# A change to a kernel

A Trainium2 kernel in raw Bass. Each change is traced through the code before it is run; then its result is given, and at the end why.

## The inputs

From the reference program:

~~~python
kernel_name = 'mk_xattn_ffn_d2_seqx_r4_0dbe17'
~~~

The reference program's inputs, by name, type and shape:

~~~text
x: float32 [8, 256, 512]
ctx_2048: float32 [8, 256, 512]
mask_SxS2_bc0: bool [256, 256]
mask_BxS2_bk0: bool [8, 256]
L0_xattn_Wq: float32 [512, 512]
L0_xattn_bq: float32 [512]
L0_xattn_Wk: float32 [128, 512]
L0_xattn_bk: float32 [128]
L0_xattn_Wv: float32 [128, 512]
L0_xattn_bv: float32 [128]
L0_xattn_Wo: float32 [512, 512]
L0_xattn_bo: float32 [512]
L0_ffn_w1: float32 [2048, 512]
L0_ffn_g1: float32 [512]
L0_ffn_w2: float32 [2048, 512]
L0_ffn_g2: float32 [512]
L0_ffn_w3: float32 [512, 2048]
L0_ffn_g3: float32 [2048]
L1_xattn_gamma: float32 []
L1_ffn_w_gate_up: float32 [4096, 512]
L1_ffn_w_down: float32 [512, 2048]
~~~

## The kernel

This version passes the check below. Parts that the changes do not touch are left out, as marked.

~~~python
from contextlib import ExitStack
from itertools import islice
import concourse.bass as bass
from concourse import mybir
ALU = mybir.AluOpType
ACT = mybir.ActivationFunctionType
AX = mybir.AxisListType
F32 = mybir.dt.float32
BF16 = mybir.dt.bfloat16
U8 = mybir.dt.uint8
P = 128
BATCH, SEQ, D = 8, 256, 512
TOKENS = BATCH * SEQ
DC = D // P
ST = SEQ // P
HEADS, GROUPS, HD = 32, 8, 16
SHARE = HEADS // GROUPS
KV = GROUPS * HD
FF = 2048
FC = FF // P
HEADS1 = 8
HD1 = SEQ // HEADS1
# ... lines 23 to 26 left out
DMA = 16
# ... lines 28 to 33 left out
R_ONES = 96
def need(engine, semaphore, value):
    if isinstance(value, int) and value <= 0:
        return
    engine.wait_ge(semaphore, value)
def hold(engine, semaphore, value, engine_steps):
    need(engine, semaphore, value)
    if not isinstance(value, int):
        engine.sem_inc(engine_steps, 1)
class Chain:
    def __init__(self, engine, semaphore, base=0, steps=None):
        self.engine, self.semaphore, self.base, self.steps, self.count = engine, semaphore, base, steps, 0
# ... lines 46 to 49 left out
def build_masked_attention(nc, io, keep, x_in, x_out):
    PARTS = (("wq", D), ("wk", KV), ("wv", KV), ("wo", D))
    ORDER = ("wk", "wv", "wq", "wo")
    W = sum(DC * n for _, n in PARTS)
# ... lines 54 to 59 left out
    with ExitStack() as ctx:
        sb = lambda name, shape, dt: ctx.enter_context(nc.sbuf_tensor(name, shape, dt))
        ones_row = sb("ones_row", [P, P], BF16)
        xz = sb("a_xz", [P, ST, D], F32)
        xr = sb("a_xr", [P, ST, D], F32)
        bn = sb("a_bn", [P, ST, 6], F32)
        mv = sb("a_mv", [P, ST, 2], F32)
        ve = sb("a_ve", [P, ST], F32)
        rstd = sb("a_rstd", [P, ST], F32)
        nmr = sb("a_shift", [P, ST], F32)
# ... lines 70 to 73 left out
        c_lo = sb("a_ctx_lo", [P, DC, SEQ], BF16)
# ... lines 75 to 82 left out
        pr = sb("a_probs", [P, 4, SHARE, SEQ], F32)
        rec = sb("a_recip", [P, 2, SEQ], F32)
# ... lines 85 to 103 left out
        OS = ctx.enter_context(nc.psum_tensor("a_psOS", [P, 2, 2, SEQ], F32))
# ... lines 105 to 112 left out
        stacked = [s["stacked0"], s["stacked1"]]
        stage = keep["w123t"][:].rearrange("p j n -> p (j n)").bitcast(F32)[:, 0:W]
# ... lines 115 to 129 left out
        def _(sp):
            def inputs(n):
                need(sp, s["zt_done"], n)
                sp.dma_start(xz[:], x_in[n * SEQ:(n + 1) * SEQ, :].rearrange("(t p) d -> p t d", p=P))\
                    .then_inc(s["xz_loaded"], DMA)
                need(sp, s["ctx_split"], 2 * n)
                sp.dma_start(cf[:], io["ctx_t"][:, n * SEQ:(n + 1) * SEQ].rearrange("(c p) t -> p c t", p=P))\
                    .then_inc(s["ctx_loaded"], DMA)
            def stack(n):
                par = n % 2
# ... lines 140 to 208 left out
        def _(pool):
# ... lines 210 to 218 left out
            def inputs(n):
                pool.wait_ge(s["ctx_loaded"], (n + 1) * DMA)
                need(pool, s["kv_proj"], n)
                g.tensor_copy(c_hi[:], cf[:]).then_inc(s["ctx_split"], 1)
                pool.wait_ge(s["ctx_split"], 2 * n + 1)
                g.tensor_tensor(c_lo[:], cf[:], c_hi[:], ALU.subtract).then_inc(s["ctx_split"], 1)
# ... lines 225 to 227 left out
                g.tensor_scalar(ve[:], mv[:, :, 1], LN_EPS, None, ALU.add).then_inc(s["rstd_done"], 1)
                pool.wait_ge(s["rstd_done"], 2 * n + 1)
                g.tensor_tensor(rstd[:], ve[:], keep["half"][:, 0:ST], ALU.pow).then_inc(s["rstd_done"], 1)
# ... lines 231 to 258 left out
        def _(act):
# ... lines 260 to 307 left out
            def piece(r):
                act.wait_ge(s["tern_loaded"], (r + 1) * DMA)
                for j in range(3):
# ... lines 311 to 313 left out
                    else:
                        act.activation(tern[:, r % 2, j, :], tern[:, r % 2, j, :], ACT.Tanh,
                                       scale=keep["inv_mean"][:, j:j + 1]).then_inc(s["tanh_done"], 1)
                load_piece(r + 1)
            def exponentials(b, e):
                g = e // 2
                need(act, s["pv_done"], GROUPS * b + g - 1)
                for jj in range(2):
                    u = 2 * e + jj
                    act.wait_ge(s["score_units"], 4 * GROUPS * b + u + 1)
                    act.activation(pr[:, e % 4, :, jj * P:(jj + 1) * P].rearrange("p r (a i) -> p a r i", a=2),
                                   B[:, u % 2, :].rearrange("p (a r i) -> p a r i", a=2, r=SHARE), ACT.Exp,
                                   scale=HD ** -0.5).then_inc(s["exp_done"], 1)
            def attend(b):
                for g in range(GROUPS):
                    exponentials(b, 2 * g)
                    exponentials(b, 2 * g + 1)
                    if g in PIECE_AT:
                        piece(piece_at(b, g))
                    if g == 5 and b + 2 < BATCH:
                        normalise(b + 2)
                    if g in (3, 5, 7):
                        out_high(b, (g - 3) // 2)
# ... lines 337 to 357 left out
        def _(dve):
            v = nc.vector
            def inputs(n):
                dve.wait_ge(s["xz_loaded"], (n + 1) * DMA)
                need(dve, s["shift_done"], ST * n)
                need(dve, s["z_ready"], ST * n)
                for t in range(ST):
                    v.bn_stats(bn[:, t, :], xz[:, t, :]).then_inc(s["bn_done"], 1)
                for t in range(ST):
                    dve.wait_ge(s["bn_done"], ST * n + t + 1)
                    v.bn_aggr(mv[:, t, :], bn[:, t, :]).then_inc(s["mv_done"], 1)
# ... lines 369 to 373 left out
            def reciprocals(b, c, half):
                dve.wait_ge(s["pv_done"], GROUPS * b + 2 * c + 2)
                need(dve, s["o_norm"], DC * b + c - 1)
                part_of = slice(half * P, (half + 1) * P)
                v.reciprocal(rec[:, c % 2, part_of], OS[:, c % 2, 1, part_of]).then_inc(s["recip_done"], 1)
# ... lines 379 to 424 left out
                        v.tensor_tensor(xr[:, t, :], X[:, 2 + t, :], xr[:, t, :], ALU.add).then_inc(s["x_updated"], 1)
# ... lines 426 to 437 left out
                v.tensor_copy(m2[:, 0], fixm[:]).then_inc(s["m_split"], 1)
                dve.wait_ge(s["m_split"], 2 * n + 1)
                v.tensor_tensor(m2[:, 1], fixm[:], m2[:, 0], ALU.subtract).then_inc(s["m_split"], 1)
            def attend(b):
                more = b + 1 < BATCH
                for g in range(GROUPS):
                    if more:
                        for u in range(sum(MAXES[:g]), sum(MAXES[:g + 1])):
                            reduce_unit(b + 1, u)
                    if g in (2, 4, 6):
                        c = g // 2 - 1
                        reciprocals(b, c, 0)
                        reciprocals(b, c, 1)
                        normalise(b, c)
                    if g == 4 and b + 2 < BATCH:
                        inputs(b + 2)
                    if g in (3, 5, 7):
                        out_low(b, (g - 3) // 2)
                    r = piece_at(b, g - 1)
                    if r is not None and r >= ROUNDS:
                        for j in range(3):
                            dve.wait_ge(s["tanh_done"], 3 * (r - ROUNDS) + j + 1)
                            v.tensor_scalar(keep["w123t"][:, j, (r - ROUNDS) * TU:(r - ROUNDS + 1) * TU], tern[:, r % 2, j, :],
                                            ROUND, ROUND, ALU.add, ALU.subtract).then_inc(s["tern_used"], 1)
                if more:
                    split_max(b + 1)
                if b == TOTAL_AT:
                    dve.wait_ge(s["tern_used"], 3 * ROUNDS)
                    v.tensor_reduce(tot[:], part[:].rearrange("p r j -> p j r"), AX.X, ALU.add).then_inc(s["total_in"], 1)
                    dve.wait_ge(s["total_done"], 1)
                    v.tensor_scalar(sc[:, 0, :], TOT, 1.0 / (D * FF), None, ALU.mult).then_inc(s["total_read"], 1)
# ... lines 469 to 494 left out
            ones = ones_row[R_ONES:P].rearrange("p (o n) -> p o n", o=1).broadcast_to([P - R_ONES, HEADS * SEQ // P, P])
# ... lines 496 to 527 left out
        def _(pe):
# ... lines 529 to 597 left out
            def max_unit(n, u):
                par, grp = n % 2, u // 2
# ... lines 600 to 614 left out
            def score_unit(b, e, jj):
                par, grp, kt, u = b % 2, e // 2, e % 2, 2 * e + jj
# ... lines 617 to 623 left out
            def weigh(b, grp):
                par, c = b % 2, grp // 2
# ... lines 626 to 639 left out
            def attend(b):
                pe.wait_ge(s["shift_loaded"], (b + 1) * DMA)
                for kt in range(2):
                    for jj in range(2):
                        score_unit(b, kt, jj)
                for g in range(GROUPS):
                    units = list(range(sum(MAXES[:g]), sum(MAXES[:g + 1]))) if b + 1 < BATCH else []
                    if g + 1 < GROUPS:
                        score_unit(b, 2 * g + 2, 0)
                        score_unit(b, 2 * g + 2, 1)
                    for u in units:
                        max_unit(b + 1, u)
                    if g + 1 < GROUPS:
                        score_unit(b, 2 * g + 3, 0)
                        score_unit(b, 2 * g + 3, 1)
                    weigh(b, g)
# ... lines 656 to 664 left out
def build_ternary_ffn(nc, io, keep, x_in, x_out):
    NT = TOKENS // P
    NF = FF // 512
    with ExitStack() as ctx:
        sb = lambda name, shape, dt: ctx.enter_context(nc.sbuf_tensor(name, shape, dt))
        xz = sb("b_xz", [P, D], F32)
# ... lines 671 to 673 left out
        bn = sb("b_bn", [P, 6], F32)
        mv = sb("b_mv", [P, 2], F32)
# ... lines 676 to 757 left out
                ch.link(g.tensor_tensor(sc[:, 1:2], sc[:, 0:1], keep["half"][:, 0:1], ALU.pow))
# ... lines 759 to 761 left out
                ch.link(g.tensor_tensor(sc[:, 5:6], sc[:, 4:5], keep["half"][:, 0:1], ALU.pow))
# ... lines 763 to 784 left out
                ch.link(g.tensor_tensor(sc3[:, 1:2], sc3[:, 0:1], keep["half"][:, 0:1], ALU.pow))
# ... lines 786 to 796 left out
        def _(act):
# ... lines 798 to 800 left out
            def step(t, before, ahead):
# ... lines 802 to 806 left out
                if before:
# ... lines 808 to 810 left out
                    act.activation(hm[:], u3[:].rearrange("p n d -> p (n d)"), ACT.Identity, scale=k3[:],
                                   bias=keep["round"][:]).then_inc(s["h_rounded"], 1)
# ... lines 813 to 822 left out
                if before:
                    act.wait_ge(s["th_done"], t)
                    act.activation(hqt[:, 0:FC // 2], TH[:, 0], ACT.Copy).then_inc(s["hqt_act"], 1)
# ... lines 826 to 829 left out
        def _(dve):
            v = nc.vector
            def prepare(t):
                dve.wait_ge(s["xz_loaded"], (t + 1) * DMA)
                hold(dve, s["kx_done"], t, s["steps"])
                v.bn_stats(bn[:], xz[:]).then_inc(s["bn_done"], 1)
                hold(dve, s["bn_done"], t + 1, s["steps"])
                v.bn_aggr(mv[:], bn[:]).then_inc(s["mv_done"], 1)
                dve.wait_ge(s["mv_done"], t + 1)
                for j in range(2):
                    v.scalar_tensor_tensor(out=u[:, j, :], in0=xz[:], scalar=mv[:, 0:1], in1=g12[:, j, :],
                                           op0=ALU.subtract, op1=ALU.mult).then_inc(s["u_done"], 1)
# ... lines 842 to 855 left out
            def step(t, before, ahead):
# ... lines 857 to 861 left out
                def gate(n):
# ... lines 863 to 866 left out
                    v.scalar_tensor_tensor(out=h[:, n, :], in0=V[:, n % 2, :], scalar=dqx_now[:, 1:2],
                                           in1=silu[:, n % 2, :], op0=ALU.mult, op1=ALU.mult).then_inc(s["h_done"], 1)
# ... lines 869 to 874 left out
                if before:
# ... lines 876 to 880 left out
                    v.tensor_scalar(hq[:], hm[:], ROUND, 127.0, ALU.subtract, ALU.min).then_inc(s["hq_done"], 1)
# ... lines 882 to 902 left out
                if before:
                    dve.wait_ge(s["d_done"], t)
                    dve.wait_ge(s["xr_loaded"], t * DMA)
                    dve.wait_ge(s["dq3_taken"], t)
                    v.scalar_tensor_tensor(out=xr[:], in0=DN[:], scalar=dq3_now[:], in1=xr[:], op0=ALU.mult,
                                           op1=ALU.add).then_inc(s["x_updated"], 1)
# ... lines 909 to 952 left out
def build_sequence_attention(nc, io, keep, x_in, x_out):
    QT = D // P
    MQ = 4 * QT
    EG = 2 * QT
    WU = 3 * DC * FF // BATCH
    WP = 3
    with ExitStack() as ctx:
        sb = lambda name, shape, dt: ctx.enter_context(nc.sbuf_tensor(name, shape, dt))
        xz = sb("c_xz", [P, ST, D], F32)
        z = sb("c_z", [P, ST, D], F32)
        xr = sb("c_xr", [P, ST, D], F32)
        z_hi = sb("c_z_hi", [P, ST, D], BF16)
        z_lo = sb("c_z_lo", [P, ST, D], BF16)
        cn = sb("c_ctx", [P, ST, D], F32)
        c_hi = sb("c_ctx_hi", [P, ST, D], BF16)
        c_lo = sb("c_ctx_lo", [P, ST, D], BF16)
        bn = sb("c_bn", [P, ST, 6], F32)
# ... lines 970 to 975 stand in the diff
        ks = [sb(f"c_ks{i}", [P, HEADS1, D], BF16) for i in range(2)]
        pr = sb("c_probs", [P, 2, 4, D], F32)
# ... lines 978 to 1031 stand in the diff
                                     io[scratch][half].rearrange("(h p) d -> p h d", p=HD1)[:, 4 * quad:4 * quad + 4])\
                            .then_inc(stacked[quad], DMA)
                if quad:
# ... lines 1035 to 1049 stand in the diff
                sp.dma_start(gamma[:], io["gamma"].rearrange("(o n) -> o n", o=1).broadcast_to([P, 1]))\
                    .then_inc(s["gamma_loaded"], DMA)
                loads(0)
                loads(1)
                halves_out(0)
                stack(0, 0, 0)
                stack(0, 0, 1)
                shift_out(0, 0)
                shift_in(0, 0, 0)
                halves_out(1)
                stack(1, 1, 0)
            def attend(b, par, n, m):
                if n is not None:
                    stack(n, 1 - par, 1)
# ... lines 1064 to 1079 stand in the diff
                    halves_out(m)
                    stack(m, par, 0)
            run(sp, first, attend)
            store(BATCH - 1)
            sp.wait_ge(s["stored"], BATCH * DMA)
        @block.gpsimd
        def _(pool):
            g = nc.gpsimd
            def context(n):
                need(pool, s["k_out"], n * 2 * DMA)
# ... lines 1090 to 1099 stand in the diff
                g.tensor_tensor(z_lo[:], z[:], z_hi[:], ALU.subtract).then_inc(s["z_lo"], 1)
            def first():
                for i in range(2):
                    g.memset(ks[i][K1:K1 + 2], 1.0).then_inc(s["init"], 1)
                pool.wait_ge(s["init"], 2)
                for n in range(2):
                    inputs(n)
# ... lines 1107 to 1130 stand in the diff
            def context(n):
# ... lines 1132 to 1141 stand in the diff
                act.activation(z_hi[:], z[:], ACT.Copy).then_inc(s["z_hi"], 1)
            def copy_shift(n, quad):
                act.wait_ge(s["mt_done"], 2 * n + quad + 1)
                need(act, s["mt_out"], (2 * n + quad) * DMA)
                act.activation(m_t[:], A[0:2 * MQ, 0, :].bitcast(BF16)[:, 0:P], ACT.Copy).then_inc(s["mt_copied"], 1)
            def exponentials(b, e, shifted=None):
                for j in range(4):
                    if j == 2 and shifted:
                        copy_shift(*shifted)
                    act.wait_ge(s["score_units"], 2 * MQ * b + 4 * e + j + 1)
                    if j == 0:
# ... lines 1153 to 1162 stand in the diff
            def attend(b, par, n, m):
                for e in range(1, EG):
                    if e == 1:
                        exponentials(b, e, (b, 1))
                    elif e == QT + 1 and n is not None:
# ... lines 1168 to 1200 stand in the diff
                    v.tensor_reduce(negm[:, u:u + 1], A[:, u % 2, :], AX.X, ALU.max, negate=True)\
                        .then_inc(s["max_done"], 1)
            def split_max(n, quad):
                dve.wait_ge(s["max_done"], MQ * (2 * n + quad + 1))
                need(dve, s["mt_done"], 2 * n + quad)
# ... lines 1206 to 1254 stand in the diff
            def maximum(n, par, quad, u):
                at = MQ * (2 * n + quad)
                if u == 0:
                    pe.wait_ge(stacked[quad], (n + 1) * 6 * DMA)
                    need(pe, s["mt_copied"], 2 * n + quad)
                need(pe, s["max_done"], at + u - 1)
                head = 4 * quad + u // QT
# ... lines 1262 to 1268 stand in the diff
                if e % QT == 0 and j == 0:
                    pe.wait_ge(s["shift_loaded"], (2 * b + e // QT + 1) * DMA)
                need(pe, s["exp_done"], 2 * MQ * b + 4 * e + j - 1)
                head, kt = 4 * (e // QT) + j, e % QT
                pe.matmul(B[:, j % 2, :], ks[par][0:K1 + 2, head, kt * P:(kt + 1) * P], qs[par][0:K1 + 2, head, :],
                          start=True, stop=True).then_inc(s["score_units"], 1)
# ... lines 1275 to 1290 stand in the diff
                pe.wait_ge(s["init"], 2)
                for quad in range(2):
                    pe.wait_ge(stacked[quad], 6 * DMA)
                    for u in range(MQ):
                        maximum(0, 0, quad, u)
                    if quad == 0:
                        shifts(0, 0)
                for j in range(4):
                    score(0, 0, 0, j)
            def attend(b, par, n, m):
                pe.wait_ge(s["v_loaded"], (b + 1) * DMA)
                for e in range(EG):
                    quad, i = e // QT, e % QT
                    units = range(max(4 * i - 1, 0), MQ if i == 3 else 4 * i + 3) if n is not None else ()
                    following = (b, par, e + 1) if e + 1 < EG else (n, 1 - par, 0)
                    units = iter(units)
                    for turn in range(6):
                        if turn == 2:
                            outputs(b, par, e)
                            if e == 0:
                                shifts(b, 1)
                            if e == QT and n is not None:
                                shifts(n, 0)
                        elif turn == 5:
                            sums(b, e)
                        elif following[0] is not None:
                            score(*following, turn - turn // 3)
                        for u in islice(units, 1 if i > 0 or turn > 2 else 0):
                            maximum(n, 1 - par, quad, u)
            run(pe, first, attend)
def build_gated_ffn(nc, io, keep, x_in, out):
    CT = 4
    NCH = TOKENS // (CT * P)
    with ExitStack() as ctx:
        sb = lambda name, shape, dt: ctx.enter_context(nc.sbuf_tensor(name, shape, dt))
        xz = sb("d_xz", [P, CT, D], F32)
        z = sb("d_z", [P, CT, D], F32)
        xr = sb("d_xr", [P, CT, D], F32)
        bn = sb("d_bn", [P, CT, 6], F32)
        mv = sb("d_mv", [P, CT, 2], F32)
        ve = sb("d_ve", [P, CT], F32)
        rstd = sb("d_rstd", [P, CT], F32)
# ... lines 1333 to 1340 left out
        s = {n: ctx.enter_context(nc.semaphore("d_" + n)) for n in names}
# ... lines 1342 to 1354 left out
        def _(sp):
            def rows(dram, c):
                return dram[bass.ds(c * CT * P, CT * P), :].rearrange("(t p) d -> p t d", p=P)
            def prepare(c):
                hold(sp, s["z_ready"], CT * c, s["steps"])
                sp.dma_start(xz[:], rows(x_in, c)).then_inc(s["xz_loaded"], DMA)
            def step(c, ahead):
# ... lines 1362 to 1364 left out
                sp.dma_start(xr[:], rows(x_in, c)).then_inc(s["xr_loaded"], DMA)
                hold(sp, s["x_updated"], CT * (c + 1), s["steps"])
                sp.dma_start(rows(out, c), xr[:]).then_inc(s["stored"], DMA)
            run(sp, prepare, lambda c: None, step)
            sp.wait_ge(s["stored"], NCH * DMA)
        @block.gpsimd
        def _(pool):
            g = nc.gpsimd
            def prepare(c):
                hold(pool, s["mv_done"], CT * (c + 1), s["steps"])
                g.tensor_scalar(ve[:], mv[:, :, 1], LN_EPS, None, ALU.add).then_inc(s["ve_done"], 1)
                pool.wait_ge(s["ve_done"], c + 1)
                g.tensor_tensor(rstd[:], ve[:], keep["half"][:, 0:CT], ALU.pow).then_inc(s["rstd_done"], 1)
            run(pool, prepare, lambda c: None, lambda c, ahead: prepare(c + 1) if ahead else None)
        @block.scalar
        def _(act):
            def transpose(c):
                for k in range(DC):
                    act.wait_ge(s["zt_done"], DC * c + k + 1)
                    act.activation(zt[0][:, k, :], GU[:, k, :], ACT.Copy).then_inc(s["zt_hi"], 1)
            def step(c, ahead):
                def high(i):
# ... lines 1387 to 1389 left out
                    act.activation(ht[0][:, i, :], h[:, i % 2, :], ACT.Copy).then_inc(s["h_hi"], 1)
# ... lines 1391 to 1401 left out
        def _(dve):
            v = nc.vector
            def prepare(c):
                dve.wait_ge(s["xz_loaded"], (c + 1) * DMA)
                need(dve, s["rstd_done"], c)
                for t in range(CT):
                    v.bn_stats(bn[:, t, :], xz[:, t, :]).then_inc(s["bn_done"], 1)
                for t in range(CT):
                    hold(dve, s["bn_done"], CT * c + t + 1, s["steps"])
                    v.bn_aggr(mv[:, t, :], bn[:, t, :]).then_inc(s["mv_done"], 1)
                dve.wait_ge(s["rstd_done"], c + 1)
                need(dve, s["zt_done"], DC * c)
                dve.wait_ge(s["mv_done"], CT * (c + 1))
                for t in range(CT):
                    v.tensor_scalar(z[:, t, :], xz[:, t, :], mv[:, t, 0:1], rstd[:, t:t + 1],
                                    ALU.subtract, ALU.mult).then_inc(s["z_ready"], 1)
            def transpose(c):
                for k in range(DC):
                    dve.wait_ge(s["zt_hi"], DC * c + k + 1)
                    v.tensor_tensor(zt[1][:, k, :], GU[:, k, :], zt[0][:, k, :], ALU.subtract).then_inc(s["zt_lo"], 1)
            def step(c, ahead):
                def low(i):
                    dve.wait_ge(s["h_hi"], FC * c + i + 1)
                    v.tensor_tensor(ht[1][:, i, :], h[:, i % 2, :], ht[0][:, i, :], ALU.subtract).then_inc(s["h_lo"], 1)
# ... lines 1426 to 1438 left out
                dve.wait_ge(s["xr_loaded"], (c + 1) * DMA)
                for t in range(CT):
                    dve.wait_ge(s["d_done"], CT * c + t + 1)
                    v.tensor_tensor(xr[:, t, :], DN[:, t, :], xr[:, t, :], ALU.add).then_inc(s["x_updated"], 1)
            run(dve, prepare, transpose, step)
        @block.tensor
        def _(pe):
            def transpose(c):
                pe.wait_ge(s["z_ready"], CT * (c + 1))
# ... lines 1448 to 1476 left out
def build(nc, io, out):
    with ExitStack() as ctx:
        sb = lambda name, shape, dt: ctx.enter_context(nc.sbuf_tensor(name, shape, dt))
        keep = {
            "ident": sb("ident", [P, P], F32), "ident_bf": sb("ident_bf", [P, P], BF16),
            "ones": sb("ones", [P, P], F32), "half": sb("minus_half", [P, 4], F32),
            "round": sb("round_bias", [P, 1], F32),
            "inv_mean": sb("inv_mean", [P, 3], F32), "level": sb("level", [P, 3], F32),
        }
        with ExitStack() as early:
            sbe = lambda name, shape, dt: early.enter_context(nc.sbuf_tensor(name, shape, dt))
            keep["w123t"] = sbe("ternary", [P, 3, DC * FF], BF16)
            with ExitStack() as first:
                sbf = lambda name, shape, dt: first.enter_context(nc.sbuf_tensor(name, shape, dt))
                W = sum(DC * n for n in (D, KV, KV, D))
# ... lines 1492 to 1498 left out
        keep["wf_hi"] = sb("last_w_hi", [P, 3 * DC * FF], BF16)
# ... lines 1500 to 1502 left out
def kernel(**inputs):
# ... lines 1504 to 1513 left out
    arrays = {
        "x": np.ascontiguousarray(np.asarray(inputs["x"]).reshape(TOKENS, D)),
        "ctx": np.ascontiguousarray(np.asarray(inputs["ctx_2048"]).reshape(TOKENS, D)),
        "ctx_t": t(np.asarray(inputs["ctx_2048"]).reshape(TOKENS, D)),
        "mask_qk": np.ascontiguousarray(np.asarray(inputs["mask_SxS2_bc0"])),
        "mask_pad": np.ascontiguousarray(np.asarray(inputs["mask_BxS2_bk0"])),
        "wq": t(inputs["L0_xattn_Wq"]), "wk": t(inputs["L0_xattn_Wk"]), "wv": t(inputs["L0_xattn_Wv"]),
        "wo": wo, "bq": t(np.asarray(inputs["L0_xattn_bq"]).reshape(DC, P)), "bk": np.asarray(inputs["L0_xattn_bk"]),
        "bv": np.asarray(inputs["L0_xattn_bv"]), "bo": np.asarray(inputs["L0_xattn_bo"]),
        "g1": np.asarray(inputs["L0_ffn_g1"]), "g2": np.asarray(inputs["L0_ffn_g2"]), "g3": np.asarray(inputs["L0_ffn_g3"]),
        "gamma": np.asarray(inputs["L1_xattn_gamma"]).reshape(1),
        "w_last": np.concatenate([chunks(inputs["L1_ffn_w_gate_up"]), chunks(inputs["L1_ffn_w_down"])], axis=1),
        "w123": np.concatenate([chunks(inputs[f"L0_ffn_w{i}"]) for i in (1, 2, 3)], axis=1),
    }
    nc = bacc.Bacc("TRN2", target_bir_lowering=False, num_devices=1)
    io = {k: nc.dram_tensor("in_" + k, a.shape, mybir.dt.from_np(a.dtype), kind="ExternalInput").ap()
          for k, a in arrays.items()}
# ... lines 1531 to 1537 stand in the diff
    build(nc, io, out)
    result = run_bass_kernel_spmd(nc, [{"in_" + k: a for k, a in arrays.items()}], core_ids=[0])
    return result.results[0]["out"].reshape(BATCH, SEQ, D)
~~~

## The check

Each version is built for the chip and then run in the instruction-level simulator with its race detector on. The run must end, and the outputs must be finite and agree with the reference within bounds. A version can fail by a data race, a semaphore race, a deadlock, NaN or inf, wrong values, a read of memory that it has not written, or a refusal by the build. The simulator fills memory that was never written with NaN and refuses most reads of bytes that still belong to an earlier tile. The race detector takes semaphore waits and drains, with what follows from them, as order. Queue order serves between TensorE's matmuls and transposes, except in the row-tile case below; on another engine it does not order a compute instruction's write after an earlier compute instruction's read, whatever the distance. It also counts as data races, when nothing orders them, two engines on one PSUM bank and 32-partition quadrant, reads included; two matmuls from different row tiles of one tiling mode into one bank and quadrant; and two Pool instructions in which different Q7 cores both read or both write the same 16 partitions, the cores being counted from each operand's start partition. A wait on an engine's compute instruction covers its earlier compute instructions. Most reads of SBUF or PSUM bytes last written under another tensor's name are refused, padding included.

## Change 1, to the kernel above

~~~diff
--- before.py
+++ after.py
@@ -970,6 +970,7 @@
         mv = sb("c_mv", [P, ST, 2], F32)
         ve = sb("c_ve", [P, ST], F32)
         rstd = sb("c_rstd", [P, ST], F32)
+        nmr = sb("c_shift", [P, ST], F32)
         gamma = sb("c_gamma", [P, 1], F32)
         vt = [sb(f"c_v{i}", [P, QT, SEQ], F32) for i in range(2)]
         qs = [sb(f"c_qs{i}", [P, HEADS1, D], BF16) for i in range(2)]
@@ -978,54 +979,52 @@
         negm = sb("c_negmax", [P, MQ], F32)
         m2 = sb("c_max_split", [P, 2, MQ], BF16)
         m_t = sb("c_max_t", [2 * MQ, P], BF16)
+        os_sb = sb("c_out_sums", [P, 2, 2, D], F32)
+        s16 = sb("c_sums", [P, D // 32], F32)
+        r16 = sb("c_sums_recip", [P, D // 32], F32)
         rec = sb("c_recip", [P, D], F32)
         ret = sb("c_ret", [P, D], F32)
         stage = sb("c_weight_stage", [P, WU], F32)
         A = ctx.enter_context(nc.psum_tensor("c_psA", [P, 2, 512], F32))
         B = ctx.enter_context(nc.psum_tensor("c_psB", [P, 2, 512], F32))
-        O = ctx.enter_context(nc.psum_tensor("c_psO", [P, 2, 512], F32))
-        S = ctx.enter_context(nc.psum_tensor("c_psS", [P, 2, 512], F32))
-        names = ("xz_loaded ctx_loaded v_loaded xr_loaded gamma_loaded bn_done mv_done ve_done rstd_done z_ready z_hi z_lo "
+        OS = ctx.enter_context(nc.psum_tensor("c_psOS", [P, 2, 2, 512], F32))
+        names = ("xz_loaded ctx_loaded v_loaded xr_loaded gamma_loaded stats_done ve_done rstd_done z_ready z_hi z_lo "
                  "c_hi c_lo q_out k_out stacked0 stacked1 max_units max_done m_split mt_done mt_copied mt_out shift_loaded "
-                 "score_units exp_done pv_done recip_done ret_done x_updated stored stage_loaded stage_hi stage_lo init steps").split()
+                 "score_units exp_done pv_done os_copied sums_moved recip_done recip_moved ret_done x_updated stored "
+                 "stage_loaded stage_split init").split()
         s = {n: ctx.enter_context(nc.semaphore("c_" + n)) for n in names}
         stacked = [s["stacked0"], s["stacked1"]]
         block = ctx.enter_context(nc.Block())
         K1 = 3 * HD1
         def run(engine, first, attend):
             first()
-            attend(0, 0, 1, 2)
-            attend(1, 1, 2, 3)
-            with engine.Fori(0, (BATCH - 4) // 2) as i:
-                attend(2 * i + 2, 0, 2 * i + 3, 2 * i + 4)
-                attend(2 * i + 3, 1, 2 * i + 4, 2 * i + 5)
-            attend(BATCH - 2, 0, BATCH - 1, None)
-            attend(BATCH - 1, 1, None, None)
+            for b in range(BATCH):
+                attend(b, b % 2, b + 1 if b + 1 < BATCH else None, b + 2 if b + 2 < BATCH else None)
         def begins(b):
             return isinstance(b, int) and b == 0
         @block.sync
         def _(sp):
             def loads(n):
-                hold(sp, s["z_ready"], n * ST, s["steps"])
+                need(sp, s["z_ready"], n * ST)
                 sp.dma_start(xz[:], x_in[bass.ds(n * SEQ, SEQ), :].rearrange("(t p) d -> p t d", p=P))\
                     .then_inc(s["xz_loaded"], DMA)
-                hold(sp, s["c_lo"], n, s["steps"])
+                need(sp, s["c_lo"], n)
                 sp.dma_start(cn[:], io["ctx"][bass.ds(n * SEQ, SEQ), :].rearrange("(t p) d -> p t d", p=P))\
                     .then_inc(s["ctx_loaded"], DMA)
             def halves_out(n):
                 for quad in range(2):
-                    hold(sp, stacked[quad], n * 6 * DMA, s["steps"])
-                hold(sp, s["c_lo"], n + 1, s["steps"])
+                    need(sp, stacked[quad], n * 6 * DMA)
+                need(sp, s["c_lo"], n + 1)
                 sp.dma_start(io["k1_scr"][0].rearrange("(t p) d -> p t d", p=P), c_hi[:]).then_inc(s["k_out"], DMA)
                 sp.dma_start(io["k1_scr"][1].rearrange("(t p) d -> p t d", p=P), c_lo[:]).then_inc(s["k_out"], DMA)
-                hold(sp, s["z_hi"], n + 1, s["steps"])
+                need(sp, s["z_hi"], n + 1)
                 sp.dma_start(io["q1_scr"][0].rearrange("(t p) d -> p t d", p=P), z_hi[:]).then_inc(s["q_out"], DMA)
-                hold(sp, s["z_lo"], n + 1, s["steps"])
+                need(sp, s["z_lo"], n + 1)
                 sp.dma_start(io["q1_scr"][1].rearrange("(t p) d -> p t d", p=P), z_lo[:]).then_inc(s["q_out"], DMA)
             def stack(n, par, quad):
-                hold(sp, s["k_out"], (n + 1) * 2 * DMA, s["steps"])
-                hold(sp, s["q_out"], (n + 1) * 2 * DMA, s["steps"])
-                hold(sp, s["pv_done"], EG * (n - 2) + QT * (quad + 1), s["steps"])
+                need(sp, s["k_out"], (n + 1) * 2 * DMA)
+                need(sp, s["q_out"], (n + 1) * 2 * DMA)
+                need(sp, s["pv_done"], EG * (n - 2) + QT * (quad + 1))
                 for dst, scratch, order in ((ks, "k1_scr", (0, 1, 0)), (qs, "q1_scr", (0, 0, 1))):
                     for row, half in enumerate(order):
                         sp.dma_start(dst[par][row * HD1:(row + 1) * HD1, 4 * quad:4 * quad + 4],
@@ -1035,15 +1034,15 @@
                     sp.dma_start(vt[par][:], io["ctx_t"][:, bass.ds(n * SEQ, SEQ)].rearrange("(c p) t -> p c t", p=P))\
                         .then_inc(s["v_loaded"], DMA)
             def shift_out(n, quad):
-                hold(sp, s["mt_copied"], 2 * n + quad + 1, s["steps"])
-                hold(sp, s["shift_loaded"], (2 * n + quad) * DMA, s["steps"])
+                need(sp, s["mt_copied"], 2 * n + quad + 1)
+                need(sp, s["shift_loaded"], (2 * n + quad) * DMA)
                 sp.dma_start(io["m1_scr"], m_t[:]).then_inc(s["mt_out"], DMA)
             def shift_in(n, par, quad):
-                hold(sp, s["mt_out"], (2 * n + quad + 1) * DMA, s["steps"])
+                need(sp, s["mt_out"], (2 * n + quad + 1) * DMA)
                 sp.dma_start(qs[par][K1:K1 + 2, 4 * quad:4 * quad + 4].rearrange("a h t -> a (h t)"),
                              io["m1_scr"].rearrange("(a n) t -> a (n t)", a=2)).then_inc(s["shift_loaded"], DMA)
             def store(b):
-                hold(sp, s["x_updated"], ST * (b + 1), s["steps"])
+                need(sp, s["x_updated"], ST * (b + 1))
                 sp.dma_start(x_out[bass.ds(b * SEQ, SEQ), :].rearrange("(t p) d -> p t d", p=P), xr[:])\
                     .then_inc(s["stored"], DMA)
             def first():
@@ -1064,16 +1063,16 @@
                 if m is not None:
                     loads(m)
                 shift_out(b, 1)
-                hold(sp, s["stage_lo"], WP * b, s["steps"])
+                need(sp, s["stage_split"], 2 * WP * b)
                 sp.dma_start(stage[:], io["w_last"][:, bass.ds(b * WU, WU)]).then_inc(s["stage_loaded"], DMA)
                 shift_in(b, par, 1)
                 if n is not None:
                     shift_out(n, 0)
+                if n is not None:
+                    shift_in(n, 1 - par, 0)
                 if not begins(b):
                     store(b - 1)
-                if n is not None:
-                    shift_in(n, 1 - par, 0)
-                hold(sp, s["stored"], b * DMA, s["steps"])
+                need(sp, s["stored"], b * DMA)
                 sp.dma_start(xr[:], x_in[bass.ds(b * SEQ, SEQ), :].rearrange("(t p) d -> p t d", p=P))\
                     .then_inc(s["xr_loaded"], DMA)
                 if m is not None:
@@ -1090,10 +1089,15 @@
                 pool.wait_ge(s["c_hi"], n + 1)
                 g.tensor_tensor(c_lo[:], cn[:], c_hi[:], ALU.subtract).then_inc(s["c_lo"], 1)
             def inputs(n):
-                hold(pool, s["mv_done"], ST * (n + 1), s["steps"])
+                need(pool, s["stats_done"], 2 * ST * (n + 1))
+                need(pool, s["z_ready"], ST * n)
                 g.tensor_scalar(ve[:], mv[:, :, 1], LN_EPS, None, ALU.add).then_inc(s["ve_done"], 1)
-                pool.wait_ge(s["ve_done"], n + 1)
-                g.tensor_tensor(rstd[:], ve[:], keep["half"][:, 0:ST], ALU.pow).then_inc(s["rstd_done"], 1)
+                pool.wait_ge(s["ve_done"], 2 * n + 1)
+                g.tensor_tensor(rstd[:], ve[:], keep["half"][:, 0:ST], ALU.pow).then_inc(s["ve_done"], 1)
+                pool.wait_ge(s["ve_done"], 2 * n + 2)
+                for t in range(ST):
+                    g.tensor_scalar(nmr[:, t:t + 1], mv[:, t, 0:1], rstd[:, t:t + 1], -1.0, ALU.mult, ALU.mult)\
+                        .then_inc(s["rstd_done"], 1)
             def low(n):
                 need(pool, s["q_out"], n * 2 * DMA)
                 pool.wait_ge(s["z_hi"], n + 1)
@@ -1107,24 +1111,28 @@
                     context(n)
                     low(n)
             def update(b, quad):
-                hold(pool, s["ret_done"], 2 * b + quad + 1, s["steps"])
-                hold(pool, s["xr_loaded"], (b + 1) * DMA, s["steps"])
+                need(pool, s["ret_done"], 2 * b + quad + 1)
+                need(pool, s["xr_loaded"], (b + 1) * DMA)
                 g.tensor_tensor(xr[:, quad, :], ret[:], xr[:, quad, :], ALU.add).then_inc(s["x_updated"], 1)
             def attend(b, par, n, m):
                 if m is not None:
                     context(m)
                     inputs(m)
                 if not begins(b):
-                    update(b - 1, 1)
-                if m is not None:
-                    low(m)
+                    update(b - 1, 0)
                 for k in range(WP):
+                    if k == 1 and not begins(b):
+                        update(b - 1, 1)
+                    if k == 1 and m is not None:
+                        low(m)
                     wf_hi, wf_lo = (keep[h][:, bass.ds(b * WU + k * WU // WP, WU // WP)] for h in ("wf_hi", "wf_lo"))
-                    hold(pool, s["stage_hi"], WP * b + k + 1, s["steps"])
+                    pool.wait_ge(s["stage_loaded"], (b + 1) * DMA)
+                    g.tensor_copy(wf_hi, stage[:, k * WU // WP:(k + 1) * WU // WP]).then_inc(s["stage_split"], 1)
+                    pool.wait_ge(s["stage_split"], 2 * (WP * b + k) + 1)
                     g.tensor_tensor(wf_lo, stage[:, k * WU // WP:(k + 1) * WU // WP], wf_hi, ALU.subtract)\
-                        .then_inc(s["stage_lo"], 1)
-                update(b, 0)
+                        .then_inc(s["stage_split"], 1)
             run(pool, first, attend)
+            update(BATCH - 1, 0)
             update(BATCH - 1, 1)
         @block.scalar
         def _(act):
@@ -1132,10 +1140,13 @@
                 act.wait_ge(s["ctx_loaded"], (n + 1) * DMA)
                 need(act, s["k_out"], n * 2 * DMA)
                 act.activation(c_hi[:], cn[:], ACT.Copy).then_inc(s["c_hi"], 1)
-            def weights(b, k):
-                act.wait_ge(s["stage_loaded"], (b + 1) * DMA)
-                act.activation(keep["wf_hi"][:, bass.ds(b * WU + k * WU // WP, WU // WP)],
-                               stage[:, k * WU // WP:(k + 1) * WU // WP], ACT.Copy).then_inc(s["stage_hi"], 1)
+            def scale(n):
+                act.wait_ge(s["rstd_done"], ST * (n + 1))
+                act.wait_ge(s["xz_loaded"], (n + 1) * DMA)
+                need(act, s["z_lo"], n)
+                for t in range(ST):
+                    act.activation(z[:, t, :], xz[:, t, :], ACT.Identity, scale=rstd[:, t:t + 1], bias=nmr[:, t:t + 1])\
+                        .then_inc(s["z_ready"], 1)
             def inputs(n):
                 act.wait_ge(s["z_ready"], ST * (n + 1))
                 need(act, s["q_out"], n * 2 * DMA)
@@ -1153,10 +1164,35 @@
                         need(act, s["pv_done"], EG * b + e - 1)
                     act.activation(pr[:, e % 2, j, :], B[:, j % 2, :], ACT.Exp, scale=HD1 ** -0.5)\
                         .then_inc(s["exp_done"], 1)
+            def results(b, quad, stage_of):
+                k = 2 * b + quad
+                if stage_of == 0:
+                    act.wait_ge(s["pv_done"], EG * b + QT * (quad + 1))
+                    need(act, s["ret_done"], k - 1)
+                    need(act, s["sums_moved"], 2 * k * DMA)
+                    act.activation(os_sb[:, quad].rearrange("p a n -> p (a n)"), OS[:, quad].rearrange("p a n -> p (a n)"), ACT.Copy)\
+                        .then_inc(s["os_copied"], 1)
+                    act.wait_ge(s["os_copied"], k + 1)
+                    act.dma_start(io["s1_scr"], os_sb[0:P:32, quad, 1, :]).then_inc(s["sums_moved"], DMA)
+                elif stage_of == 1:
+                    act.wait_ge(s["sums_moved"], (2 * k + 1) * DMA)
+                    need(act, s["recip_done"], k)
+                    act.dma_start(s16[:], io["s1_scr"].rearrange("j (a q) -> (j a) q", q=D // 32)).then_inc(s["sums_moved"], DMA)
+                elif stage_of == 2:
+                    act.wait_ge(s["recip_done"], k + 1)
+                    need(act, s["recip_moved"], 2 * k * DMA)
+                    act.dma_start(io["r1_scr"].rearrange("j (a q) -> (j a) q", q=D // 32), r16[:]).then_inc(s["recip_moved"], DMA)
+                else:
+                    act.wait_ge(s["recip_moved"], (2 * k + 1) * DMA)
+                    need(act, s["ret_done"], k)
+                    act.dma_start(rec[:], io["r1_scr"].rearrange("j (o q) -> j o q", o=1).broadcast_to([4, 32, D]))\
+                        .then_inc(s["recip_moved"], DMA)
             def first():
                 context(0)
+                scale(0)
                 inputs(0)
                 context(1)
+                scale(1)
                 copy_shift(0, 0)
                 inputs(1)
                 exponentials(0, 0)
@@ -1168,33 +1204,38 @@
                         exponentials(b, e, (n, 0))
                     else:
                         exponentials(b, e)
+                    if e == 1 and not begins(b):
+                        results(b - 1, 0, 3)
+                        results(b - 1, 1, 0)
+                    if e in (2, 4, 5) and not begins(b):
+                        results(b - 1, 1, (e + 1) // 2)
+                    if e in (5, 6):
+                        results(b, 0, e - 5)
                     if e == 2 and m is not None:
                         context(m)
-                    if e == QT + 1 and m is not None:
+                    if e == 4 and m is not None:
+                        scale(m)
+                    if e == QT + 2 and m is not None:
                         inputs(m)
-                    if e in (3, 6, 7):
-                        weights(b, (3, 6, 7).index(e))
                 if n is not None:
                     exponentials(n, 0)
+                results(b, 0, 2)
             run(act, first, attend)
+            results(BATCH - 1, 0, 3)
+            for stage_of in range(4):
+                results(BATCH - 1, 1, stage_of)
         @block.vector
         def _(dve):
             v = nc.vector
             def inputs(n):
                 dve.wait_ge(s["xz_loaded"], (n + 1) * DMA)
-                need(dve, s["rstd_done"], n)
+                need(dve, s["rstd_done"], ST * n)
+                need(dve, s["z_ready"], ST * n)
                 for t in range(ST):
-                    v.bn_stats(bn[:, t, :], xz[:, t, :]).then_inc(s["bn_done"], 1)
+                    v.bn_stats(bn[:, t, :], xz[:, t, :]).then_inc(s["stats_done"], 1)
                 for t in range(ST):
-                    hold(dve, s["bn_done"], ST * n + t + 1, s["steps"])
-                    v.bn_aggr(mv[:, t, :], bn[:, t, :]).then_inc(s["mv_done"], 1)
-            def scale(n):
-                dve.wait_ge(s["rstd_done"], n + 1)
-                need(dve, s["z_lo"], n)
-                dve.wait_ge(s["mv_done"], ST * (n + 1))
-                for t in range(ST):
-                    v.tensor_scalar(z[:, t, :], xz[:, t, :], mv[:, t, 0:1], rstd[:, t:t + 1],
-                                    ALU.subtract, ALU.mult).then_inc(s["z_ready"], 1)
+                    need(dve, s["stats_done"], ST * 2 * n + ST + t)
+                    v.bn_aggr(mv[:, t, :], bn[:, t, :]).then_inc(s["stats_done"], 1)
             def maxima(n, quad, units):
                 for u in units:
                     dve.wait_ge(s["max_units"], MQ * (2 * n + quad) + u + 1)
@@ -1206,49 +1247,46 @@
                 v.tensor_copy(m2[:, 0, :], negm[:]).then_inc(s["m_split"], 1)
                 dve.wait_ge(s["m_split"], 2 * (2 * n + quad) + 1)
                 v.tensor_tensor(m2[:, 1, :], negm[:], m2[:, 0, :], ALU.subtract).then_inc(s["m_split"], 1)
-            def reciprocals(b, quad, k):
-                dve.wait_ge(s["pv_done"], EG * b + QT * (quad + 1))
-                need(dve, s["ret_done"], 2 * b + quad)
-                v.reciprocal(rec[:, k * P:(k + 1) * P], S[:, quad, k * P:(k + 1) * P]).then_inc(s["recip_done"], 1)
+            def reciprocals(b, quad):
+                k = 2 * b + quad
+                dve.wait_ge(s["sums_moved"], 2 * (k + 1) * DMA)
+                need(dve, s["recip_moved"], (2 * k - 1) * DMA)
+                v.reciprocal(r16[:], s16[:]).then_inc(s["recip_done"], 1)
             def finish(b, quad):
-                dve.wait_ge(s["recip_done"], QT * (2 * b + quad + 1))
-                need(dve, s["x_updated"], 2 * b + quad)
-                v.scalar_tensor_tensor(out=ret[:], in0=O[:, quad, :], scalar=gamma[:], in1=rec[:],
+                k = 2 * b + quad
+                dve.wait_ge(s["recip_moved"], 2 * (k + 1) * DMA)
+                need(dve, s["x_updated"], k)
+                v.scalar_tensor_tensor(out=ret[:], in0=os_sb[:, quad, 0, :], scalar=gamma[:], in1=rec[:],
                                        op0=ALU.mult, op1=ALU.mult).then_inc(s["ret_done"], 1)
             def first():
                 dve.wait_ge(s["gamma_loaded"], DMA)
                 inputs(0)
-                scale(0)
+                inputs(1)
                 for quad in range(2):
                     maxima(0, quad, range(MQ))
                     split_max(0, quad)
-                    if quad == 0:
-                        inputs(1)
-                        scale(1)
             def attend(b, par, n, m):
                 for quad in range(2):
-                    last = (b, 0) if quad else (b - 1, 1)
-                    ends = quad == 1 or not begins(b)
                     for k in range(QT):
                         if n is not None:
                             maxima(n, quad, range(4 * k, 4 * k + 2))
-                        if ends and k < 3:
-                            reciprocals(*last, k)
-                        elif ends:
-                            finish(*last)
+                        if quad == 0 and k == 2 and not begins(b):
+                            finish(b - 1, 0)
+                        if quad == 0 and k == 3 and not begins(b):
+                            reciprocals(b - 1, 1)
+                        if quad == 1 and k == 2 and not begins(b):
+                            finish(b - 1, 1)
+                        if quad == 1 and k == 3:
+                            reciprocals(b, 0)
                         if n is not None:
                             maxima(n, quad, range(4 * k + 2, 4 * k + 4))
-                        if ends and k == 0:
-                            reciprocals(*last, 3)
-                        if quad == 0 and k == 2 and m is not None:
+                        if quad == 0 and k == 1 and m is not None:
                             inputs(m)
                     if n is not None:
                         split_max(n, quad)
-                    if quad == 0 and m is not None:
-                        scale(m)
             run(dve, first, attend)
-            for k in range(QT):
-                reciprocals(BATCH - 1, 1, k)
+            finish(BATCH - 1, 0)
+            reciprocals(BATCH - 1, 1)
             finish(BATCH - 1, 1)
         @block.tensor
         def _(pe):
@@ -1262,7 +1300,7 @@
                 pe.matmul(A[:, u % 2, :], qs[par][0:K1, head, (u % QT) * P:(u % QT + 1) * P],
                           ks[par][0:K1, head, :], start=True, stop=True).then_inc(s["max_units"], 1)
             def shifts(n, quad):
-                hold(pe, s["m_split"], 2 * (2 * n + quad + 1), s["steps"])
+                need(pe, s["m_split"], 2 * (2 * n + quad + 1))
                 pe.transpose(A[0:2 * MQ, 0, :].bitcast(BF16)[:, 0:P], m2[:].rearrange("p a n -> p (a n)"),
                              keep["ident_bf"][:]).then_inc(s["mt_done"], 1)
             def score(b, par, e, j):
@@ -1275,16 +1313,16 @@
             def outputs(b, par, e):
                 kt = e % QT
                 if kt == 0:
-                    need(pe, s["ret_done"], 2 * b + e // QT - 1)
+                    need(pe, s["os_copied"], 2 * b + e // QT - 1)
                 pe.wait_ge(s["exp_done"], 2 * MQ * b + 4 * e + 4)
                 for j in range(4):
                     o = (4 * (e // QT) + j) * HD1
-                    pe.matmul(O[32 * j:32 * j + 32, e // QT, :], vt[par][:, kt, o:o + HD1], pr[:, e % 2, j, :],
+                    pe.matmul(OS[32 * j:32 * j + 32, e // QT, 0, :], vt[par][:, kt, o:o + HD1], pr[:, e % 2, j, :],
                               start=(kt == 0), stop=(kt == QT - 1))
             def sums(b, e):
                 kt = e % QT
                 for j in range(4):
-                    last = pe.matmul(S[32 * j:32 * j + 32, e // QT, :], keep["ones"][:, 0:32], pr[:, e % 2, j, :],
+                    last = pe.matmul(OS[32 * j:32 * j + 32, e // QT, 1, :], keep["ones"][:, 0:32], pr[:, e % 2, j, :],
                                      start=(kt == 0), stop=(kt == QT - 1))
                 last.then_inc(s["pv_done"], 1)
             def first():
@@ -1531,7 +1569,7 @@
     for name, shape, dt in (("pad_rows", (BATCH, GROUPS * SEQ), BF16), ("k_scr", (2, HD, GROUPS, SEQ), BF16),
                             ("q_scr", (2, HD, HEADS, SEQ), BF16), ("m_scr", (4 * GROUPS, 4 * P), BF16),
                             ("k1_scr", (2, SEQ, D), BF16), ("q1_scr", (2, SEQ, D), BF16),
-                            ("m1_scr", (HEADS1 * DC, P), BF16), ("x1", (TOKENS, D), F32),
+                            ("m1_scr", (HEADS1 * DC, P), BF16), ("s1_scr", (4, D), F32), ("r1_scr", (4, D), F32), ("x1", (TOKENS, D), F32),
                             ("x2", (TOKENS, D), F32), ("x3", (TOKENS, D), F32)):
         io[name] = nc.dram_tensor(name, shape, dt, kind="Internal").ap()
     out = nc.dram_tensor("out", (TOKENS, D), F32, kind="ExternalOutput").ap()
~~~

### Trace

1. Hunks in order.
 - Allocation: `nmr` is added; `os_sb`, `s16`, `r16` are added; `O` and `S` become `OS [P,2,2,512]`. Semaphores are merged or added: `stats_done`, `os_copied`, `sums_moved`, `recip_moved`, `stage_split`; `steps` goes.
 - `run`: the Fori becomes a Python loop, and `hold` becomes `need`.
 - sync: `shift_in(n,…)` moves before `store(b-1)`; the stage load waits on `stage_split`.
 - gpsimd: `inputs` makes `ve`, `rstd`, `nmr`; `update` moves; the Pool makes `wf_hi` and `wf_lo`.
 - scalar: `scale` and `results` are added (four DMAs per quad through `s1_scr`, `r1_scr`).
 - vector: `scale` is removed, `reciprocals` works on `s16`, `finish` reads `os_sb`.
 - tensor: `outputs` and `sums` write `OS`; the wait is `os_copied`.
 - kernel: two DRAM scratches.

2. Space. PSUM: A 2 banks, B 2, OS 2·2·2 KiB = 4 banks, total 8, as before. SBUF grows by `os_sb` 2·2·512·4 = 8192 bytes, `s16` and `r16` 64 each, `nmr` 8. The total needs a size left out (that of `wf_lo`): `wf_hi` and `wf_lo` are 3·4·2048·2 = 49152 each if both are alike, 98304. Inside: `xz`, `z`, `xr`, `cn` 4·4096 = 16384; four BF16 halves 4·2048 = 8192; `vt` 2·4·256·4 = 8192; `qs` and `ks` 4·8·512·2 = 32768; `pr` 2·4·512·4 = 16384; `rec`, `ret` 4096; `stage` WU = 3·4·2048/8 = 3072, 12288 bytes; `os_sb` 8192; `m_t` 256, `negm` 64, `m2` 64, small ones about 300. Sum: 16384+8192+8192+32768+16384+4096+12288+8192+700 = 107196. With 98304 that is 205500; the keeps `ident` 512, `ident_bf` 256, `ones` 512, others about 50 give about 206830. The usable size is about 208 KiB = 212992. It is some 6 KiB clear, if padding is small. Lines 1492 to 1498 and 1500 to 1502 could hold more, but they are not printed.

3. Pool `inputs(n)`. `need(stats_done, 4(n+1))`. DVE raises `stats_done` by 2 bn_stats then 2 bn_aggr per n, so 4(n+1) is the end of n. DVE's bn_aggr t waits `4n+2+t`: for t=0, both stats are done; for t=1, 4n+3. Is the count met only by those increments? All come from one in-order engine; t=1 waits for its predecessor, harmless. `ve_done`: 2n+1 then 2n+2, both Pool. `nmr` by tensor_scalar of `mv` and `rstd` with immediates: a pointer scalar plus -1.0 immediate, `mv[:, t, 0:1]` of one element. Likely legal: on Pool `tensor_scalar` already runs with immediates. Overwrite of `rstd`/`nmr` while ScalarE reads: `need(z_ready, ST*n)` covers it. Of `ve` and Pool's own earlier reads: `ve_done` 2n reached before, observed by the wait. `mv` overwritten by DVE: `need(rstd_done, ST*n)` covers both Pool reads, and `z_ready` covers `xz`. `bn` is rewritten after bn_aggr of n-1: `rstd_done` 2n implies `stats_done` 4n, transitively.

4. ScalarE `scale(n)`: waits `rstd_done`, `xz_loaded`, `z_lo` n. Its own read of `z` in `z_hi` n-1: is it ordered before the write? Pool's `low(n-1)` waits `z_hi` n, so `z_lo` n covers it. Then `inputs` waits `z_ready`. sync's `loads(n)` overwrites `xz` after `z_ready` 2n; DVE's bn_stats read precedes that through `rstd_done`.
   Sync wait in `loads`: m=b+2 but `xz` holds b+1? `loads(m)` waits `z_ready` ≥ 2m, i.e. z of m-1 done. Good. `first`: `loads(1)` waits `z_ready` 2 from `scale(0)`; `c_lo` 1 from Pool. Pool first is `inputs(0)`, `inputs(1)`, then probably context and low for each n. Printed: `for n in range(2): inputs(n)`, then `context(n)`, `low(n)`.

5. Question: does startup deadlock? The fragment shows in `first` of Pool: `inputs(n)` then `context(n)`, `low(n)` indented deeper at 20 spaces. The hunk line numbers: old 1107 is shown as context in the diff: `context(n)` and `low(n)` at 1107–1108. So the loop is `for n in range(2): inputs(n); context(n); low(n)`. Pool: inputs(0), context(0), low(0), inputs(1)… ACT: context(0), scale(0), inputs(0), context(1), scale(1). scale(1) needs `z_lo` 1: from low(0), which needs `z_hi` 1 from ACT inputs(0). Pool context(0) needs `c_hi` 1. Pool inputs(1): `z_ready` 2 done, `stats_done` 8: DVE inputs(1) needs `xz_loaded` 32, sync `loads(1)`: `z_ready` 2, `c_lo` 1. No cycle. ACT inputs(1) needs `q_out` 32 for n=1: sync halves_out(0), fine. ACT context(1) needs `k_out` 32, also from halves_out(0). But sync order: halves_out(0), stack(0,0,0), (0,0,1), shift_out(0,0) waits `mt_copied` 1. ACT `copy_shift(0,0)` comes after scale(1): scale(1) needs `rstd_done` 4, all earlier loads; fine. PE shifts(0,0) needs `m_split` 2 from DVE, which did inputs(1) first; fine. ACT inputs(1) before exponentials(0,0): `q_out` 32 fine. Then halves_out(1): `stacked` 96, `c_lo` 2, `z_lo` 2.

6. Loop, attend(0): sync loads(2) needs `z_ready` 4, `c_lo` 2: met. stage load at b=0: `need` 0. shift_out(0,1) waits `mt_copied` 2: ACT exponentials(0,1,(0,1)), PE shifts(0,1) at e=0. ACT scale(2) at e=4: needs `rstd_done` 6, Pool inputs(2), preceded by context(2): `c_hi` 3 from ACT context(2) at e=2. That needs `ctx_loaded` 48, loads(2), and `k_out` 64 from halves_out(1) in first. And `z_lo` 2 is done in first. DVE inputs(2) at quad 0 k=1, `z_ready` 4 met. ACT inputs(2) at e=6: `q_out` 64. Pool low(2) at k==1 after weights k=0: needs `stage_loaded` 16, issued after shift_out(0,1). ACT e=4 needs shift_in(0,0,1) for scores of e≥4; sync does so after the stage. Fine.

7. Results cadence: results(b,0,0) at e=5: needs `pv_done` 8b+4: PE sums(e=3). Then the `os_copied` wait, DMA out. Stage 1 at e=6: `recip_done` 2b; DVE's reciprocals(b-1,1) ran in quad 0. Then DVE reciprocals(b,0) at quad 1 k=3, waits `sums_moved` 2(2b+1)·16 = 32 at b=0: two DMAs done. Stage 2 at the end of attend waits `recip_done` 2b+1. ACT blocks on DVE's quad 1 k=3, whose maxima(n,1) units 12 and 13 need PE. PE at e=7 issues score(n,·,0,·), needing `exp_done` from ACT: exponentials(n,0) precede stage 2. Good. exponentials(n,0) at e=0 needs `shift_loaded` for n quad 0: shift_in(n) now precedes store(b-1), so it needs no update. shift_in's `mt_out`: shift_out(n,0), `mt_copied` at ACT e=5, before results(b,0,0). fine.

8. Next attend(b≥1): ACT e=1: results(b-1,0,3), waits `recip_moved` (2k+1)·16 with k=2(b-1): issued at the previous end. `ret_done` k: finish(b-2,1) ran in attend(b-1) quad 1 k=2. results(b-1,1,0): `pv_done` 8b, `ret_done` k-1 = 2(b-1), `sums_moved` 2k·16 earlier. `os_sb[:,quad]` of two bs back needs `ret_done` k-1: finish of k-2 is the (k-1)th. Correct count.
   Is PE held? `outputs` e=0 of b needs `os_copied` 2b-1, at e=4 needs 2b: results(b-1,1,0) at e=1. ACT e=1 needs scores for e=1, PE progresses through e=0 with `os_copied` 2b-1 (quad 0 of b-1, done at e=5). PE at quad 0 writes OS[:,0] after `os_copied` 2b-1, right: 2(b-1)+0 counts as 2b-1. Good.
   DVE finish(b-1,0) at quad 0 k=2 waits `recip_moved` 2(k+1)·16 issued at ACT e=1, and `x_updated` 2(b-1): Pool update(b-2,1). reciprocals(b-1,1) at k=3 needs `sums_moved` stage 1 at e=2: (2+1)//2 = 1. e=4: 5//2 = 2; e=5: 3. Stage 2 at e=4 waits `recip_done`; DVE k=3 also needs maxima 14 units of quad 0 before (u 12, 13), which PE issues at e=3. PE at e=3 issues score e=4, which needs `exp_done` of e=3/4 terms; ACT at e=4 has already finished exponentials(4). PE's e=3 sums and units need `pr` of e=3 done. Units for i=3 go to 16, issued in e=3 turns. Fine, since ACT e=4 exponentials already need PE's e=3 turns up to 5 to score (e+1=4). The score j=3 comes at turn 4; the maxima after it hang only on DVE. Good.
   DVE inputs(m) at k=1: `xz_loaded` for m, sync loads(m) at the start after stack(n,…,1), whose wait is `pv_done` 8(n-2)+8 = 8b, earlier. `z_ready` ST·m earlier. Good.

9. Question: Pool update(b-1,0) before weights: waits `ret_done` 2b-1, finish at quad 0 k=2; and `xr_loaded` 16b. Sync loads `xr` b-1 in attend(b-1), after `stored`. Then update(b-1,1) after k=0 weights, `ret_done` 2b: DVE quad 1 k=2. Stage load for b is issued after shift_out(b,1), waiting `stage_split` 6b: previous attend's, whose weights end after update(b-2,1), fine. low(m) now waits for update(b-1,1). Sync: store(b-1) waits `x_updated` 2b, after shift_in(n). Then halves_out(m) needs `z_lo` m+1. ACT scale(m) at e=4 needs `z_lo` m: low of n in attend(b-1), past. Fine.
   DVE finish(b-1,1) at quad 1 k=2 needs stage 3 at ACT e=5 and `x_updated` 2b-1 from update(b-1,0). No cycle. `ret` overwritten after Pool read. Good.
   Does ACT scale(m) at e=4 wait on Pool inputs(m)? It precedes update. results stage 2 precedes it.

10. DMA data: `os_sb[0:P:32, quad, 1, :]`, dim 0 stepping 32 partitions. The Trainium skill says a compute operand's dim 0 must step one row; for DMAs it says the partition comes from dim 0, which this respects. `s1_scr [4,512]` as `(j a) q`, q=16: 128 rows of 16; a = 32. `s16` partition 32j+a holds sums 16a..; `r1_scr` returns likewise, then broadcast to 32 partitions for j. `rec [P,D]` against `[4,32,D]`: element counts agree; the shapes differ, and a passing line pairs `[P,1]` loads by equal shape only. `k`-style flattenings are used elsewhere (`"a h t -> a (h t)"`) to equalise 2-D shapes. Whether the DMA accepts a 2-D destination against a 3-D source of equal count is not stated; by row order it would be right values.

11. Semaphores of DMAs: `sums_moved` and `recip_moved` each alternate two DMAs. Stage 1 waits (2k+1)·16 before its issue; stage 0 waits `sums_moved` 2k·16 before. So one in flight. `recip_moved` stage 2 waits 2k·16, stage 3 waits (2k+1)·16. No mixing. `r16` rewriting waits (2k-1)·16, the read of r16 for k-1: 2(k-1)+1. Right. `s16` reload waits `recip_done` k. `rec` reload waits `ret_done` k. `s1_scr` rewrite waits both. `xz_loaded`, `v_loaded`: loads one at a time through `z_ready`. `stage_loaded` waits behind `stage_split`.
   ACT's DMA reads `os_sb` after `os_copied`. The `OS` copy is one instruction over two banks: 1024 fp32 within 4K free. PE concurrently writes OS[:,1] banks 2 and 3 when quad 0 is copied. Disjoint. The reads of `OS` wait `pv_done`, set on the last sums matmul; it covers earlier ones. Column tiles at 32j are same row tile (K=128).

12. `hold` to `need`: sync's missing `sem_inc` matters only to `steps`, removed. Is a `shift_in` write to `qs[par]` rows 96.. before scores read of two batches back? stack's `pv_done` covered quad 0 for n and quad 1. For quad 0 stack(m,par,0) at the end of attend(b) waits `pv_done` 8(m-2)+4. Fine. `wf_hi` is now written by Pool; the FFN reads it after the block. Pool's `wf_lo` reads it after `stage_split` 2(3b+k)+1, self-incremented, exact. The last: results(7,0,2) at end, then 3, quad 1; DVE finish(7,0), reciprocals, finish; Pool update(7,0), (7,1); store(7). ACT results(7,1,0): `ret_done` 14, which is finish(6,1). results(7,1,1) needs `recip_done` 15. No cycle. Semaphores stay within small counts; `max_units` 256.

13. Weighing. Every traced wait closes; the riskiest new access is the DVE read of `rec` after the `r1_scr` broadcast, closed by `dve.wait_ge(s["recip_moved"], 2 * (k + 1) * DMA)`. Residual doubts are the `[P,D]` against `[4,32,D]` DMA shapes, and the SBUF total with unseen lines. The forecast is a pass.

Verdict before the run: it passes the check (chance of passing: 77 in 100).

### Result

The version passed the check. It also gave the right result on a Trainium2 chip.

## Why change 1 passed

A near version deadlocked:

~~~text
DeadlockException: Deadlock detected!
simulate(): machine quiescent with 49 timeline(s) still parked — deadlock:
  core 0 I-10126: parked on SemWait { wait: SyncWait { sync_type: semaphore, id: 225, ant_name: Some("c_exp_done"), wait_mode: sem_ge_imm, wait_value: Some(41), wait_reg: None }, receive_overhead_ns: 29 }
  core 0 I-7604: parked on SemWait { wait: SyncWait { sync_type: semaphore, id: 221, ant_name: Some("c_mt_copied"), wait_mode: sem_ge_imm, wait_value: Some(5), wait_reg: None }, receive_overhead_ns: 0 }
  core 0 I-7919: parked on SemWait { wait: SyncWait { sync_type: semaphore, id: 233, ant_name: Some("c_ret_done"), wait_mode: sem_
~~~

From that version to this one (the hunks that bear on the fault; 7 others are left out):

~~~diff
--- before.py
+++ after.py
@@ -980,5 +980,5 @@
         m2 = sb("c_max_split", [P, 2, MQ], BF16)
         m_t = sb("c_max_t", [2 * MQ, P], BF16)
-        os_sb = sb("c_out_sums", [P, 2, D], F32)
+        os_sb = sb("c_out_sums", [P, 2, 2, D], F32)
         s16 = sb("c_sums", [P, D // 32], F32)
         r16 = sb("c_sums_recip", [P, D // 32], F32)
@@ -1167,21 +1169,23 @@
                 if stage_of == 0:
                     act.wait_ge(s["pv_done"], EG * b + QT * (quad + 1))
-                    need(act, s["ret_done"], k)
-                    need(act, s["sums_out"], k * DMA)
-                    act.activation(os_sb[:].rearrange("p a n -> p (a n)"), OS[:, quad].rearrange("p a n -> p (a n)"), ACT.Copy)\
+                    need(act, s["ret_done"], k - 1)
+                    need(act, s["sums_moved"], 2 * k * DMA)
+                    act.activation(os_sb[:, quad].rearrange("p a n -> p (a n)"), OS[:, quad].rearrange("p a n -> p (a n)"), ACT.Copy)\
                         .then_inc(s["os_copied"], 1)
                     act.wait_ge(s["os_copied"], k + 1)
-                    act.dma_start(io["s1_scr"], os_sb[0:P:32, 1, :]).then_inc(s["sums_out"], DMA)
+                    act.dma_start(io["s1_scr"], os_sb[0:P:32, quad, 1, :]).then_inc(s["sums_moved"], DMA)
                 elif stage_of == 1:
-                    act.wait_ge(s["sums_out"], (k + 1) * DMA)
+                    act.wait_ge(s["sums_moved"], (2 * k + 1) * DMA)
                     need(act, s["recip_done"], k)
-                    act.dma_start(s16[:], io["s1_scr"].rearrange("j (a q) -> (j a) q", q=D // 32)).then_inc(s["sums_in"], DMA)
+                    act.dma_start(s16[:], io["s1_scr"].rearrange("j (a q) -> (j a) q", q=D // 32)).then_inc(s["sums_moved"], DMA)
                 elif stage_of == 2:
                     act.wait_ge(s["recip_done"], k + 1)
-                    act.dma_start(io["r1_scr"].rearrange("j (a q) -> (j a) q", q=D // 32), r16[:]).then_inc(s["recip_out"], DMA)
+                    need(act, s["recip_moved"], 2 * k * DMA)
+                    act.dma_start(io["r1_scr"].rearrange("j (a q) -> (j a) q", q=D // 32), r16[:]).then_inc(s["recip_moved"], DMA)
                 else:
-                    act.wait_ge(s["recip_out"], (k + 1) * DMA)
+                    act.wait_ge(s["recip_moved"], (2 * k + 1) * DMA)
+                    need(act, s["ret_done"], k)
                     act.dma_start(rec[:], io["r1_scr"].rearrange("j (o q) -> j o q", o=1).broadcast_to([4, 32, D]))\
-                        .then_inc(s["recip_in"], DMA)
+                        .then_inc(s["recip_moved"], DMA)
             def first():
                 context(0)
@@ -1244,12 +1250,12 @@
             def reciprocals(b, quad):
                 k = 2 * b + quad
-                dve.wait_ge(s["sums_in"], (k + 1) * DMA)
-                need(dve, s["recip_out"], k * DMA)
+                dve.wait_ge(s["sums_moved"], 2 * (k + 1) * DMA)
+                need(dve, s["recip_moved"], (2 * k - 1) * DMA)
                 v.reciprocal(r16[:], s16[:]).then_inc(s["recip_done"], 1)
             def finish(b, quad):
                 k = 2 * b + quad
-                dve.wait_ge(s["recip_in"], (k + 1) * DMA)
+                dve.wait_ge(s["recip_moved"], 2 * (k + 1) * DMA)
                 need(dve, s["x_updated"], k)
-                v.scalar_tensor_tensor(out=ret[:], in0=os_sb[:, 0, :], scalar=gamma[:], in1=rec[:],
+                v.scalar_tensor_tensor(out=ret[:], in0=os_sb[:, quad, 0, :], scalar=gamma[:], in1=rec[:],
                                        op0=ALU.mult, op1=ALU.mult).then_inc(s["ret_done"], 1)
             def first():
@@ -1265,15 +1271,15 @@
                         if n is not None:
                             maxima(n, quad, range(4 * k, 4 * k + 2))
+                        if quad == 0 and k == 2 and not begins(b):
+                            finish(b - 1, 0)
                         if quad == 0 and k == 3 and not begins(b):
                             reciprocals(b - 1, 1)
-                        if quad == 1 and k == 0 and not begins(b):
+                        if quad == 1 and k == 2 and not begins(b):
                             finish(b - 1, 1)
-                        if quad == 1 and k == 2:
+                        if quad == 1 and k == 3:
                             reciprocals(b, 0)
                         if n is not None:
                             maxima(n, quad, range(4 * k + 2, 4 * k + 4))
-                        if quad == 0 and k == 1 and not begins(b):
-                            finish(b - 1, 0)
-                        if quad == 0 and k == 2 and m is not None:
+                        if quad == 0 and k == 1 and m is not None:
                             inputs(m)
                     if n is not None:
~~~

The order most easily broken is the ring ScalarE, VectorE, TensorE in `attend(b)`: ScalarE copies `OS` into `os_sb` between exponentials, VectorE frees the buffer in `finish` between maxima, and TensorE issues maxima between scores that need the exponentials.

In the near version `os_sb` held one quad, and stage 0 waited `need(act, s["ret_done"], k)`. For `results(0, 1, 0)`, after e = 1 of `attend(1)`, that is `ret_done` 1, from `finish(0, 0)`, which VectorE reached only after the maxima of units 6 and 7. TensorE, at e = 1 turn 3, waits `exp_done` 32+8+2-1 = 41 for the score e = 2, j = 2, ahead of unit 6. ScalarE had delivered 40. The ring is closed.

The message prints the 41. It also prints `c_mt_copied` 5, the sync engine's `shift_out(2, 0)` waiting behind the ring, and a `c_ret_done` wait cut before its value, likely ScalarE or Pool, both of which want 1.

Here `os_sb[:, quad]` has a half per quad and the wait is `need(act, s["ret_done"], k - 1)`: 2(b-1), met by `finish(b - 2, 1)` in the previous `attend`. ScalarE therefore goes on to e = 2. The rule is from the code: no engine may wait on work queued behind its own later output.

The trace in hindsight. Step 8 decided it: it counted the stage 0 wait as `ret_done` 2(b-1), met one `attend` earlier, and followed the unit and score turns.

False words:
- Step 4, "Pool first is `inputs(0)`, `inputs(1)`, then probably context and low": each turn of that loop does `inputs(n)`, `context(n)`, `low(n)`, as step 5 then reads it.
- Step 8, "of two bs back": the earlier use of `os_sb[:, quad]` is k-2, one batch back.
- Step 8, "turns up to 5": the last score of the following e is issued at turn 4 (4 - 4 // 3 = 3).
- Step 11, "`v_loaded`: loads one at a time through `z_ready`": that load waits `k_out`, `q_out` and `pv_done` in `stack`.

The pass settles step 10's doubt over `rec` against `[4, 32, D]` and step 2's over space, which rested on left-out lines.

To carry over. When an evacuation copy is put between an engine's other work, find the instruction that frees its buffer and what stands before that one in its queue; if that needs the copying engine's later output, one cure is to let the wait reach back to an earlier round, as a second buffer half allows here.
